# A change to a kernel

A Trainium2 kernel in raw Bass. Each change is traced through the code before it is run; then its result is given, and at the end why.

## The inputs

From the reference program:

~~~python
kernel_name = 'mk_seq_preln_d1_jaxref_r2_5c68e9'
_drawn_inputs = setup_inputs
def setup_inputs(seed: int=0):
    np.random.seed(seed)
    _w = jnp.asarray
    def _L0_attn_setup():
        import jax, jax.numpy as jnp
        import numpy as np
        import math
        B, N, E, D = (4, 4096, 512, 64)
        key = jax.random.key(seed)
        kx, kq, kk, kv, ko = jax.random.split(key, 5)
        x = jax.random.normal(kx, (B, N, E), dtype=jnp.float32)
        wq = jnp.sign(jax.random.normal(kq, (D, E), dtype=jnp.float32)) / math.sqrt(E)
        wk = jnp.sign(jax.random.normal(kk, (D, E), dtype=jnp.float32)) / math.sqrt(E)
        wv = jnp.sign(jax.random.normal(kv, (D, E), dtype=jnp.float32)) / math.sqrt(E)
        wo = jnp.sign(jax.random.normal(ko, (E, D), dtype=jnp.float32)) / math.sqrt(D)
        return {'x': x, 'wq': wq, 'wk': wk, 'wv': wv, 'wo': wo}
    _L0_attn_in = _L0_attn_setup()
    def _L0_ffn_setup():
        import jax, jax.numpy as jnp
        import numpy as np
        EPS = 1e-06
        SINKHORN_ITERS = 8
        def _sinkhorn(logits, num_iters=SINKHORN_ITERS, eps=EPS):
            t = jnp.log(jnp.clip(logits, eps, None))
            for _ in range(num_iters):
                t = t - jax.nn.logsumexp(t, axis=-2, keepdims=True)
                t = t - jax.nn.logsumexp(t, axis=-1, keepdims=True)
            return jnp.exp(t)
        key = jax.random.key(seed)
        k1, k2, k3 = jax.random.split(key, 3)
        b, n, d, e, h = (4, 2048, 512, 8, 1)
        x = jax.random.normal(k1, (b, n, d), dtype=jnp.float32)
        gate_w = jax.random.normal(k2, (h, d, e), dtype=jnp.float32) * d ** (-0.5)
        experts = jax.random.normal(k3, (e, d, d), dtype=jnp.float32) * d ** (-0.5)
        return {'x': x, 'gate_w': gate_w, 'experts': experts}
    _L0_ffn_in = _L0_ffn_setup()
    _d = {'L0_attn_x': _L0_attn_in['x'], 'L0_attn_wq': _L0_attn_in['wq'], 'L0_attn_wk': _L0_attn_in['wk'], 'L0_attn_wv': _L0_attn_in['wv'], 'L0_attn_wo': _L0_attn_in['wo'], 'L0_ffn_gate_w': _L0_ffn_in['gate_w'], 'L0_ffn_experts': _L0_ffn_in['experts']}
    _x0 = _d['L0_attn_x']
    _d['L0_attn_x'] = jax.random.normal(jax.random.fold_in(jax.random.key(seed), 1), (8, 4096, 512), dtype=_x0.dtype)
    del _x0
    return _d
def setup_inputs(seed=0):
    import zlib
    import numpy as np
    out = dict(_drawn_inputs(seed))
    spreads = {}
    factors = {'L0_ffn_gate_w': 32.529, 'L0_ffn_experts': 31.91}
    for name, (base, spread) in spreads.items():
        noise = np.random.default_rng([zlib.crc32(name.encode()), seed]).standard_normal(out[name].shape)
        drawn = base * np.exp(spread * noise) if base else spread * noise
        out[name] = jnp.asarray(drawn.astype(out[name].dtype))
    for name, factor in factors.items():
        out[name] = (out[name] * factor).astype(out[name].dtype)
    return out
~~~

## The kernel

This version passes the check below. Parts that the changes do not touch are left out, as marked.

~~~python
from contextlib import ExitStack
def linear_attention_moe_kernel(nc, x, wq, wk, wv, wo, gate_w, experts, out):
    import concourse.bass as bass
    from concourse import mybir
    F32, F16, I32 = mybir.dt.float32, mybir.dt.float16, mybir.dt.int32
    ALU, ACT, AX = mybir.AluOpType, mybir.ActivationFunctionType, mybir.AxisListType
    P = 128
    B, N, E = x.shape
    D = wq.shape[0]
    X = experts.shape[0]
    CH = E // P
    TB = N // P
    K = B * TB
    GT = 4
    NPAIR = K // 2
    PB = TB // 2
    LAG = PB + 2
    RING = PB + 8
    CAP = N // X
    LN_EPS, CLIP_EPS, ITERS = 1e-5, 1e-6, 8
    OUT_SCALE = (3.0 / D) ** 0.5
    SY, SW, SQ, SGATE, SLOG, SX = 64.0, 256.0, 64.0, 16.0, 1.0 / 16, 16.0
    NC = 3 * D + X
    NA2 = X + 1
    QKV0 = NA2 + X
    LW = 2 * (NA2 + X)
    RB = 6
    AHEAD = 8
    TILES = -(-(K + X) // (RB * AHEAD)) * RB * AHEAD
    TABLE = TILES + AHEAD
    WIN = CAP // P + 1
    WX = WIN * X
    HT = TB // 2
    ROUNDS, SB = ITERS, 4
    BITS, BB = 30, 6
    SLOPE = 4.0
    NA = HT * P // 2
    EMPTY = float(1 << 20)
    ctx = ExitStack()
    with ctx:
        def sb(name, shape, dt):
            return ctx.enter_context(nc.sbuf_tensor(name, shape, dt))
        def pb(name, shape, dt):
            return ctx.enter_context(nc.psum_tensor(name, shape, dt))
        def sem(name):
            return ctx.enter_context(nc.semaphore(name))
        big = sb("big", [P, RING * 2 * E], F32)
        xr = big[:, :].rearrange("p (l t e) -> p l t e", l=RING, t=2)
        HE = X * CH * E // 2
# ... lines 50 to 58 left out
        y_w = sb("y_pair", [P, GT * E], F32)
        y_hi = y_w[:, 0:GT * E // 2].bitcast(F16).rearrange("p (i e) -> p i e", i=GT)
        y_lo = y_w[:, GT * E // 2:].bitcast(F16).rearrange("p (i e) -> p i e", i=GT)
        qkv = sb("qkv", [P, 2, 2, 3, 2, D], F16)
        w_hi = sb("w_hi", [P, CH, NC + X], F16)
        w_lo = sb("w_lo", [P, CH, NC + X], F16)
        woT = sb("woT", [P, E + NA2], F32)
        en = sb("en", [P, 2, D], F32)
        en_half = sb("en_half", [P, D], F32)
        g_hi = sb("g_hi", [P, 2, E + NA2], F16)
        g_lo = sb("g_lo", [P, 2, E + NA2], F16)
        ident = sb("ident", [P, P], F32)
        ident16 = sb("ident16", [P, P], F16)
        zero16 = sb("zero16", [P, P], F16)
        nid16 = sb("nid16", [P, P], F16)
        stats = sb("stats", [P, 2, GT, 6], F32)
        mv = sb("mv", [P, 2, GT, 2], F32)
        mvx = sb("mvx", [P, K, 2], F32)
        ssq1 = sb("ssq1", [P, K], F32)
        squares = sb("squares", [P, GT, E], F16)
        vpe = sb("vpe", [P, GT], F32)
        rstd = sb("rstd", [P, GT], F32)
        rs = sb("rs", [P, 2, 2], F32)
        nm = sb("nm", [P, 2, 2], F32)
        vpx = sb("vpx", [P, 2, 2], F32)
        nmr = sb("nmr", [P, 2, GT], F32)
        mhalf = sb("mhalf", [P, GT], F32)
        eps_s = sb("eps_s", [P, 1], F32)
        eps_1 = sb("eps_1", [P, 1], F32)
        LG = max((NPAIR + LAG) * LW + 2 * X, (2 * P + 6 * WX) * HT // 2)
        lg = sb("lg", [P, LG], F32)
        lgp = lg[:, 0:(NPAIR + LAG) * LW].rearrange("p (s c) -> p s c", c=LW)
        bank = [pb(f"bank{i}", [P, 512], F32) for i in range(2)]
        q_banks = pb("q_banks", [P, 3 * 512], F32)
        bank += [q_banks[:, i * 512:(i + 1) * 512] for i in range(3)]
        bank += [pb(f"bank{i}", [P, 512], F32) for i in range(5, 8)]
        p_xT, p_qkv, p_out, p_en, p_qT = bank[0:2], bank[2:4], bank[4:6], bank[6], bank[7]
        p_qT16 = p_qT[:, 0:P].bitcast(F16)
        sd = big[:, 8 * E:]
        wall = sd[0:D, 0:3 * E].rearrange("p (m e) -> p m e", m=3)
        wod = sd[:, 3 * E:4 * E].rearrange("p (c r d) -> p c r d", c=CH, r=2)
        gw = sd[:, 4 * E:4 * E + CH * X].rearrange("p (c j) -> p c j", c=CH)
        gwc = sd[:, 5 * E:5 * E + CH * X].rearrange("p (c j) -> p c j", c=CH)
        inv_e = sb("inv_e", [P, P], F32)
        BX, KX = B * X, K * X
        gates = sb("gates", [P, KX], F32)
        work_a = sb("work_a", [P, KX], F32)
        work_b, work_c = qT_w[:, 0:KX], qT_w[:, KX:2 * KX]
        g_halves = gates[:, :].rearrange("p (b h t j) -> p h t b j", b=B, h=2, t=HT)
        g_order = work_a[:, :].rearrange("p (t h b j) -> p t h b j", t=HT, h=2, b=B)
        gT = y_w[0:2 * BX, 0:HT * P]
        sd0 = sb("sd0", [P, K], F32)
        r1 = sb("r1", [P, K], F32)
        y0_w = y0[:, :, :].rearrange("p i e -> p (i e)")
        row, row_r = y0_w[:, 0:K], y0_w[:, K:2 * K]
        pos_i, lo_i, hi_i = (y0_w[:, (2 + i) * K:(3 + i) * K].bitcast(I32) for i in range(3))
        m_max, lo16, hi16 = (y0_w[:, 5 * K + i * K // 2:5 * K + (i + 1) * K // 2].bitcast(F16) for i in range(3))
        var1 = y0_w[:, 7 * K:8 * K]
# ... lines 117 to 148 left out
        before = sb("before", [P, P], F32)
# ... lines 150 to 193 left out
        s_y = sem("y_done")
        s_T = sem("y_transposed")
        s_hi = sem("y_high_part_done")
        s_lo = sem("y_rest_done")
        s_qkv = sem("qkv_done")
        s_ql = sem("qkv_rest_done")
# ... lines 200 to 257 left out
            def __init__(self, eng, sem):
                self.eng, self.sem, self.n = eng, sem, 0
            def __call__(self, ins, rounds=0):
                self.n += 1
                ins.then_inc(self.sem, 1)
                self.eng.wait_ge(self.sem, rounds + self.n)
                self.eng.nop(nofuse=True)
        def by_tile(a):
            return a.rearrange("p (b t j) -> p b t j", b=B, j=X)
        def to_tiles(a):
            return a.rearrange("p (b j) -> p b j", b=B).unsqueeze(2).to_broadcast([P, B, TB, X])
# ... lines 269 to 276 left out
            def load(q):
                sp.dma_start(xr[:, q % RING], x_v[q // PB, q % PB]).then_inc(s_ld[q % 4], 16)
            def stored(m):
                sp.wait_ge(s_st[m % 2], (m // 2 + 1) * 16)
# ... lines 281 to 304 left out
        def _(pool):
            count = [0]
            def link(ins, others=0):
                count[0] += 1 + others
                ins.then_inc(s_pool, 1)
                pool.wait_ge(s_pool, count[0])
            nc.gpsimd.memset(mhalf[:, :], -0.5)
            nc.gpsimd.memset(zero16[:, :], 0.0)
            nc.gpsimd.memset(inv_e[:, :], 1.0 / E)
            nc.gpsimd.memset(ident16[:, :], 0.0)
            nc.gpsimd.memset(nid16[:, :], 0.0)
            link(nc.gpsimd.memset(ident[:, :], 0.0))
            for m, v in ((ident, 1.0), (ident16, 1.0), (nid16, -1.0 / SX)):
                pool.affine_select(out=m[:, :], in_=m[:, :], compare_op=ALU.not_equal, fill=v, base=0,
                                   pattern=[[-1, P]], channel_multiplier=1).then_inc(s_const, 1)
            def normalise(q):
                h = q % 2
                v, m, r = vpx[:, h], nm[:, h], rs[:, h]
                pool.wait_ge(s_mv, 2 * q + 2)
                nc.gpsimd.tensor_scalar(v, mvx[:, 2 * q:2 * q + 2, 1], LN_EPS, SY ** -2, ALU.add, ALU.mult).then_inc(s_pool, 1)
                link(nc.gpsimd.tensor_scalar(m, mvx[:, 2 * q:2 * q + 2, 0], -1.0, None, ALU.mult), 1)
                link(nc.gpsimd.tensor_tensor(r, v, mhalf[:, 0:2], ALU.pow))
                for i in range(2):
                    k = 2 * q + i
                    if k >= 4:
                        pool.wait_ge(s_T, k - 3)
                    nc.gpsimd.tensor_scalar(y0[:, k % 4], xr[:, q % RING, i], m[:, i:i + 1], r[:, i:i + 1],
                                            ALU.add, ALU.mult).then_inc(s_y, 1)
                nc.gpsimd.tensor_tensor(sd0[:, 2 * q:2 * q + 2], v, r, ALU.mult).then_inc(s_sd, 1)
            nc.gpsimd.memset(one1[:, :], 1.0)
            nc.gpsimd.memset(eps_s[:, :], LN_EPS * SY ** -2)
            nc.gpsimd.memset(eps_1[:, :], LN_EPS)
            nc.gpsimd.memset(ones1[:, :], 1.0)
            I = dict(allow_small_or_imprecise_dtypes=True)
            nc.gpsimd.iota(win_x[:, :], [[P * WIN, X]], base=0, channel_multiplier=0, **I)
            nc.gpsimd.iota(iota_t[:, :], [[1, TABLE]], base=0, channel_multiplier=0, **I)
            nc.gpsimd.iota(iota_c[:, :, :], [[1, WX], [0, HT]], base=0, channel_multiplier=0, **I)
            nc.gpsimd.iota(tok_a[:, :], [[P, B]], base=0, channel_multiplier=1, **I)
            nc.gpsimd.iota(tok_b[:, :], [[1, TB]], base=1, channel_multiplier=0, **I)
            nc.gpsimd.iota(win_f[:, :], [[-WIN, X]], base=0, channel_multiplier=1, **I)
            for r in range(BITS):
                nc.gpsimd.memset(bits_f[:, r:r + 1], float(1 << (BITS - 1 - r)))
                nc.gpsimd.memset(bits_2f[:, r:r + 1], float((1 << (BITS - 1 - r)) | (1 << (BITS - 1 - r)) // 2))
            nc.gpsimd.memset(bits_f[:, BITS:BITS + 1], 0.0)
            nc.gpsimd.memset(mask_a[:, :], 1.0)
            nc.gpsimd.memset(mask_b[:, :], 1.0)
            nc.gpsimd.memset(pair[:, :], 0.0)
            nc.gpsimd.memset(quarter[:, :], 1.0 / SLOPE)
            nc.gpsimd.memset(before[:, :], 1.0).then_inc(s_const2, 1)
            pool.wait_ge(s_const2, 1)
            pool.affine_select(out=before[:, :], in_=before[:, :], compare_op=ALU.is_gt, fill=0.0, base=0,
# ... lines 356 to 393 left out
            def scatter(i):
                pool.indirect_dma_start(rows, bass.IndirectOffsetOnAxis(ap=idx_s[:, i:i + 1], axis=0), yo[:, i], None,
                                        bounds_check=B * N - 1, oob_is_err=False).then_inc(s_sc[i], 16)
# ... lines 397 to 402 left out
            def gather(j):
                pool.indirect_dma_start(xg[:, j], None, rows,
                                        bass.IndirectOffsetOnAxis(ap=idx_g[:, j:j + 1], axis=0),
                                        bounds_check=B * N - 1, oob_is_err=False).then_inc(s_ga[j], 16)
# ... lines 407 to 424 left out
                                pool.nop()
                            pool.nop()
                with pool.Else():
                    pool.nop()
                pool.nop()
            for i in range(4):
                pool.wait_ge(s_sc[i], nq * 16 + 16)
                pool.nop(nofuse=True)
            for j in range(AHEAD):
                pool.wait_ge(s_ga[j], (nq + (1 - j // 4)) // 2 * 16 + 16)
                pool.nop(nofuse=True)
        @block.scalar
        def _(act):
            for h in range(2):
                act.wait_ge(s_setup_pe, h + 1)
                for c in range(2):
                    ins = nc.scalar.activation(w_hi[:, 2 * h + c, X:NC], bank[h][:, c * 3 * D:(c + 1) * 3 * D],
                                               ACT.Copy, scale=SW)
                ins.then_inc(s_setup_a, 1)
            nc.scalar.activation(w_hi[:, :, NC:NC + X], gw, ACT.Copy, scale=SGATE)
            nc.scalar.activation(w_hi[:, :, 0:X], gw, ACT.Copy, scale=SGATE).then_inc(s_setup_a, 1)
            act.wait_ge(s_setup_pe, 3)
            nc.scalar.activation(woT[:, 0:E], bank[2][:, :], ACT.Copy).then_inc(s_setup_a, 1)
            act.wait_ge(s_setup_pe, 5)
            nc.scalar.activation(woT[:, E:E + NA2], bank[4][:, 0:NA2], ACT.Copy).then_inc(s_setup_a, 1)
            def high(q, i):
                k = 2 * q + i
                act.wait_ge(s_T, k + 1)
                nc.scalar.activation(y_hi[:, k % 4], p_xT[i][:, :], ACT.Copy).then_inc(s_hi, 1)
            def square(m, i):
                k = 2 * m + i
                act.wait_ge(s_x1, k + 1)
                if k >= 4:
                    act.wait_ge(s_sq, k - 3)
                nc.scalar.activation(squares[:, k % 4], xr[:, m % RING, i], ACT.Square, bias=mvx[:, k, 0:1], scale=-1.0,
                                     accum_out=ssq1[:, k:k + 1]).then_inc(s_sq, 1)
            def qkv_high(s):
                act.wait_ge(s_qkv, s + 1)
                nc.scalar.activation(qkv[:, s % 2, :, :, 0, :].rearrange("p t m d -> p (t m) d"),
                                     p_qkv[s % 2][:, QKV0:QKV0 + 6 * D].rearrange("p (m d) -> p m d", m=6),
                                     ACT.Copy, scale=SQ / (SY * SW))
            def logits(s, a1, a2):
                act.wait_ge(s_qkv, s + 1)
                first, w = (0, NA2 + X) if a1 and a2 else (NA2, X) if a1 else (0, NA2)
                step = (QKV0 + 6 * D if a1 else NA2 + 2 * NC) - first
                src = q_banks[:, (s % 2) * 512 + first:(s % 2) * 512 + first + 2 * step]
                place = s * LW + first
                gap = w if a1 else NA2 + 2 * X
                dst = lg[:, place:place + 2 * gap]
                nc.scalar.activation(dst.rearrange("p (i c) -> p i c", i=2)[:, :, 0:w],
                                     src.rearrange("p (i c) -> p i c", i=2)[:, :, 0:w], ACT.Copy).then_inc(s_lg, 1)
            def g_high(b, s):
                act.wait_ge(s_g, b + 1)
                nc.scalar.activation(g_hi[:, b % 2, E:E + NA2], p_qkv[(s + 1) % 2][:, 0:NA2], ACT.Copy,
                                     scale=OUT_SCALE * SLOG / (SQ * SQ)).then_inc(s_gh, 1)
                nc.scalar.activation(g_hi[:, b % 2, 0:E], p_out[0][:, :], ACT.Copy, scale=OUT_SCALE / (SQ * SQ)).then_inc(s_gh, 1)
            def copy_qT(s):
                act.wait_ge(s_qt, s + 1)
                nc.scalar.activation(qT[:, s % RING].rearrange("p t n -> p (t n)"), p_qT16, ACT.Copy).then_inc(s_qc, 1)
            high(0, 0)
            high(0, 1)
            for s in range(NPAIR + LAG):
                m = s - LAG
                a1, a2 = s < NPAIR, m >= 0
                if s + 1 < NPAIR:
                    high(s + 1, 0)
                if a2:
                    square(m, 0)
                if a1:
                    qkv_high(s)
                logits(s, a1, a2)
                if s % PB == 1 and PB < s <= NPAIR + 1:
                    g_high(s // PB - 1, s)
                if s + 1 < NPAIR:
                    high(s + 1, 1)
                if 0 < s <= NPAIR:
                    copy_qT(s - 1)
                if a2:
                    square(m, 1)
            act.wait_ge(s_var1, 1)
            nc.scalar.activation(var1, var1, ACT.Sqrt, bias=eps_1[:, :]).then_inc(s_sd1, 1)
            def expert_high(j):
                act.wait_ge(s_ex[j % 4], 16 * (j // 4 + 1))
                nc.scalar.activation(e_hi[:, j], e_f[:, j % 4], ACT.Copy, scale=SX).then_inc(s_eh, 1)
            def expert_rest(j):
                for c in range(CH):
                    act.wait_ge(s_ep, j * CH + c + 1)
                    nc.scalar.activation(e_lo[:, j, c], bank[6 + c % 2][:, :], ACT.Copy, scale=SX).then_inc(s_el, 1)
            expert_high(0)
            expert_high(1)
            for j in range(X - 1):
                expert_rest(j)
                if j + 2 < X:
                    expert_high(j + 2)
            act.wait_ge(s_gates, 1)
            for q in range(4):
                for h in range(2):
                    t = slice(q * HT // 4, (q + 1) * HT // 4)
                    ins = nc.scalar.activation(g_order[:, t, h], g_halves[:, h, t], ACT.Copy)
                ins.then_inc(s_go, 1)
            for q in range(4):
                act.wait_ge(s_gt, q + 1)
                w = HT * P // 4
                nc.scalar.activation(gT[:, q * w:(q + 1) * w], bank[1 + q][0:2 * BX, 0:w], ACT.Copy).then_inc(s_gc, 1)
            act.wait_ge(s_gc, 4)
            junk_a = qT_w[0:2 * BX, KX:KX + NA // 2].bitcast(F16)
# ... lines 531 to 538 left out
            with act.Fori(0, B) as b:
                for h in range(2):
                    act.wait_ge(s_eq, b * 2 + h + 1)
                    act.wait_ge(s_list, b * 2 + h + 1)
                    act.nop(nofuse=True)
                    nc.scalar.activation(oh_w[:, h, 0], eq_w[:, h], ACT.Copy, scale=tok_a[:, bass.ds(b, 1)]).then_inc(s_ea, 1)
                act.wait_ge(s_list, b * 2 + 4)
                act.nop(nofuse=True)
                nc.scalar.activation(win_list[0:2 * WX, bass.ds(b, 1)], bank[1][0:2 * WX, 0:P], ACT.Copy).then_inc(s_wl, 1)
            act.wait_ge(s_table, 3)
            nq = act.value_load(nq_i[0:1, 0:1], min_val=1, max_val=TILES // 4)
            def row_high(i, n):
                act.wait_ge(s_fT, n + 1)
                nc.scalar.activation(y_hi[:, i], p_xT[i % 2][:, :], ACT.Copy).then_inc(s_fhi, 1)
            def row_sd(i, n):
                act.wait_ge(s_fmv, n + 1)
                act.nop(nofuse=True)
                nc.scalar.activation(vpe[:, i:i + 1], mv[:, 0, i, 1:2], ACT.Sqrt, bias=eps_s[:, :],
                                     scale=SY ** -2).then_inc(s_fsd, 1)
            def row_y(i, j, n):
                act.wait_ge(s_frs, n + 1)
                act.nop(nofuse=True)
                nc.scalar.activation(y0[:, i], xg[:, j], ACT.Identity, bias=nmr[:, 0, i:i + 1],
                                     scale=rstd[:, i:i + 1]).then_inc(s_fy, 1)
            nc.scalar.activation(idx_g[:, :], table[:, 0:AHEAD], ACT.Copy).then_inc(s_idx, 1)
            row_sd(0, 0)
            row_sd(1, 1)
# ... lines 566 to 572 left out
            with act.Fori(0, TILES // (AHEAD * RB)) as block_of_rounds:
                with act.If(block_of_rounds * (2 * RB) < nq):
                    with act.Fori(0, RB) as r_in_block:
                        r = block_of_rounds * RB + r_in_block
                        for h in range(2):
                            with act.If(r * 2 + h < nq):
                                for i in range(4):
# ... lines 580 to 586 left out
                                    act.nop(nofuse=True)
                                    nc.scalar.activation(idx_g[:, j:j + 1], table[:, bass.ds(n + AHEAD, 1)], ACT.Copy)
                                    nc.scalar.activation(idx_s[:, i:i + 1], table[:, bass.ds(n, 1)], ACT.Copy).then_inc(s_idx, 1)
                            with act.Else():
                                act.nop()
# ... lines 592 to 594 left out
                act.nop()
        @block.vector
        def _(dve):
            for h in range(2):
                dve.wait_ge(s_setup_a, h + 1)
                for c in range(2):
                    ins = nc.vector.scalar_tensor_tensor(
                        w_lo[:, 2 * h + c, X:NC], bank[h][:, c * 3 * D:(c + 1) * 3 * D], SW,
                        w_hi[:, 2 * h + c, X:NC], ALU.mult, ALU.subtract)
                ins.then_inc(s_setup_v, 1)
            dve.wait_ge(s_setup_a, 3)
            for f in (0, NC):
                nc.vector.scalar_tensor_tensor(w_lo[:, :, f:f + X], gw, SGATE, w_hi[:, :, f:f + X],
                                               ALU.mult, ALU.subtract)
            dve.wait_ge(s_setup_pe, 4)
            nc.vector.tensor_tensor(gwc, gw, bank[3][:, 0:X].unsqueeze(1).to_broadcast([P, CH, X]),
                                    ALU.subtract).then_inc(s_setup_v, 1)
            def x_stats(q, i):
                k = 2 * q + i
                if i == 0:
                    dve.wait_ge(s_ld[q % 4], (q // 4 + 1) * 16)
                nc.vector.bn_stats(stats[:, q % 2, i], xr[:, q % RING, i]).then_inc(s_bn, 1)
            def x_moments(q):
                for i in range(2):
                    dve.wait_ge(s_bn, 2 * q + i + 1)
                    nc.vector.bn_aggr(mvx[:, 2 * q + i], stats[:, q % 2, i]).then_inc(s_mv, 1)
            def rest(q, i):
                k = 2 * q + i
                dve.wait_ge(s_hi, k + 1)
                nc.vector.tensor_tensor(y_lo[:, k % 4], p_xT[i][:, :], y_hi[:, k % 4], ALU.subtract).then_inc(s_lo, 1)
            def qkv_rest(s):
                dve.wait_ge(s_lg, s + 1)
                nc.vector.scalar_tensor_tensor(qkv[:, s % 2, :, :, 1, :].rearrange("p t m d -> p (t m) d"),
                                               p_qkv[s % 2][:, QKV0:QKV0 + 6 * D].rearrange("p (m d) -> p m d", m=6),
                                               SQ / (SY * SW), qkv[:, s % 2, :, :, 0, :].rearrange("p t m d -> p (t m) d"),
                                               ALU.mult, ALU.subtract).then_inc(s_ql, 1)
            def add(m, i):
                dve.wait_ge(s_o, 2 * m + i + 1)
                nc.vector.scalar_tensor_tensor(xr[:, m % RING, i], p_out[i][:, :], 1.0 / SQ, xr[:, m % RING, i],
                                               ALU.mult, ALU.add).then_inc(s_x1, 1)
            def energy(b):
                dve.wait_ge(s_en, b + 1)
                nc.vector.tensor_copy(en_half[:, :], p_en[:, 0:D]).then_inc(s_half, 1)
                dve.wait_ge(s_half, b + 1)
                nc.vector.tensor_tensor(en[:, :, :], p_en[:, D:2 * D].unsqueeze(1).to_broadcast([P, 2, D]),
                                        en_half[:, :].unsqueeze(1).to_broadcast([P, 2, D]), ALU.add).then_inc(s_ec, 1)
            def g_rest(b, s):
                dve.wait_ge(s_gh, 2 * b + 1)
                nc.vector.scalar_tensor_tensor(g_lo[:, b % 2, E:E + NA2], p_qkv[(s + 1) % 2][:, 0:NA2],
                                               OUT_SCALE * SLOG / (SQ * SQ), g_hi[:, b % 2, E:E + NA2],
                                               ALU.mult, ALU.subtract).then_inc(s_g9, 1)
                dve.wait_ge(s_gh, 2 * b + 2)
                nc.vector.scalar_tensor_tensor(g_lo[:, b % 2, 0:E], p_out[0][:, :], OUT_SCALE / (SQ * SQ),
                                               g_hi[:, b % 2, 0:E], ALU.mult, ALU.subtract).then_inc(s_gl, 1)
            for q in range(3):
                for i in range(2):
                    x_stats(q, i)
                x_moments(q)
            rest(0, 0)
            rest(0, 1)
            for s in range(NPAIR + LAG):
                m = s - LAG
                g_step = s % PB == 1 and PB < s <= NPAIR + 1
                if g_step:
                    energy(s // PB - 1)
                if m >= 0:
                    add(m, 0)
                if s + 1 < NPAIR:
                    rest(s + 1, 0)
                if s + 3 < NPAIR:
                    x_stats(s + 3, 0)
                if m >= 0:
                    add(m, 1)
                if s < NPAIR:
                    qkv_rest(s)
                if g_step:
                    g_rest(s // PB - 1, s)
                if s + 1 < NPAIR:
                    rest(s + 1, 1)
                if s + 3 < NPAIR:
                    x_stats(s + 3, 1)
                    x_moments(s + 3)
            chain = Chain(dve, s_dve)
            V = nc.vector
            A, Bw, Cw = work_a[:, :], work_b, work_c
            G = gates[:, :]
            def tiles(a):
                return a.rearrange("p (k j) -> p k j", j=X)
            def rows_(a):
                return a.unsqueeze(2).to_broadcast([P, K, X])
            def by_expert(a):
                return a.rearrange("p (b j t) -> p b j t", b=B, j=X)
            def sums(a):
                return V.tensor_reduce(part[:, :].rearrange("p (b j) -> p b j", b=B), by_expert(a), AX.X, ALU.add)
            G2 = Bw
            total = bank[0][:, 0:BX]
            def by_pair(a):
                return a.rearrange("p (s i) -> p s i", i=2)
            mean_o = lgp[:, LAG:LAG + NPAIR, X:LW:LW // 2 + X]
            dve.wait_ge(s_sq, K)
            dve.wait_ge(s_lg, NPAIR + LAG)
            chain(V.scalar_tensor_tensor(by_pair(var1), mean_o, (SQ * SLOG) ** -2, mean_o, ALU.mult, ALU.mult))
            V.scalar_tensor_tensor(var1, ssq1[:, :], 1.0 / E, var1, ALU.mult, ALU.subtract).then_inc(s_var1, 1)
            dve.wait_ge(s_sd, NPAIR)
            chain(V.tensor_tensor(A.rearrange("p (s i j) -> p s i j", i=2, j=X),
                                  lgp[:, 0:NPAIR, NA2:NA2 + 2 * X].rearrange("p s (i j) -> p s i j", i=2),
                                  by_pair(sd0[:, :]).unsqueeze(3).to_broadcast([P, NPAIR, 2, X]), ALU.mult))
# ... lines 702 to 770 left out
            def by_row(a):
                return a.rearrange("p (b t j) -> p b j t", b=B, j=X)
            def rows3(a):
                return a.rearrange("p (b j t) -> p b j t", b=B, j=X)
            def rows2(a):
                return a.rearrange("p (r t) -> p r t", t=TB)
            def of_row(a):
                return a.unsqueeze(2).to_broadcast([P, BX, TB])
            def of_row3(a):
                return a.rearrange("p (b j) -> p b j", b=B).unsqueeze(3).to_broadcast([P, B, X, TB])
            def f16(a):
                b = a.bitcast(F16)
                return b[:, 0:KX], b[:, KX:2 * KX]
            def starts(scan):
                ends = rows2(scan)[:, :, TB - 1]
                V.tensor_copy(prev[:, 1:BX], ends[:, 0:BX - 1])
                chain(V.memset(prev[:, 0:1], 0.0))
                chain(V.tensor_tensor(part[:, :], ends, prev[:, :], ALU.subtract))
                V.engine_nop().then_inc(s_part, 1)
            (above, equal), (prefix, low), (flag, chosen) = f16(Bw), f16(Cw), f16(A)
# ... lines 791 to 799 left out
            dve.wait_ge(s_sum, ROUNDS + 1)
            chain(V.tensor_tensor(lim[:, :], lim[:, :], total, ALU.subtract))
            chain(V.tensor_tensor(rows2(low), rows2(prefix), of_row(lim[:, :]), ALU.is_lt))
            chain(V.tensor_tensor(low, low, equal, ALU.mult))
# ... lines 804 to 816 left out
            def xb(a):
                return a[:, :].rearrange("p (j b) -> p j b", j=X)
            V.tensor_reduce(tot[:, :], counts, AX.X, ALU.add)
            chain(V.tensor_copy(xb(sel), counts))
            chain(V.tensor_tensor_scan(excl[:, :], one1[:, :].to_broadcast([P, BX]), sel[:, :], 0.0, ALU.mult, ALU.add))
            chain(V.tensor_tensor(excl[:, :], excl[:, :], sel[:, :], ALU.subtract))
            chain(V.tensor_scalar(nt_i[:, :], tot[:, :], P - 1.0, None, ALU.add))
            chain(V.tensor_single_scalar(nt_i[:, :], nt_i[:, :], 7, ALU.arith_shift_right))
            chain(V.tensor_copy(nt_f[:, :], nt_i[:, :]))
            chain(V.tensor_tensor_scan(cum[:, :], one1[:, :].to_broadcast([P, X]), nt_f[:, :], 0.0, ALU.mult, ALU.add))
            chain(V.tensor_tensor(start[:, :], cum[:, :], nt_f[:, :], ALU.subtract))
            chain(V.tensor_scalar(nq_i[:, :], cum[:, X - 1:X], 1.0, 3.0, ALU.max, ALU.add))
            V.tensor_single_scalar(nq_i[:, :], nq_i[:, :], 2, ALU.arith_shift_right).then_inc(s_table, 1)
            chain(V.scalar_tensor_tensor(corr[:, :], start[:, :], float(P), xb(excl)[:, :, 0], ALU.mult, ALU.subtract))
            chain(V.tensor_tensor(xb(base_i), xb(excl), corr[:, :].unsqueeze(2).to_broadcast([P, X, B]), ALU.add))
            V.tensor_single_scalar(tile_i[:, :], base_i[:, :], 7, ALU.arith_shift_right)
            chain(V.tensor_single_scalar(off_i[:, :], base_i[:, :], P - 1, ALU.bitwise_and))
            V.tensor_copy(tile_f[:, :], tile_i[:, :])
            chain(V.tensor_tensor(xb(off_f), xb(off_i), win_x[:, :].unsqueeze(2).to_broadcast([P, X, B]), ALU.add))
            chain(V.tensor_tensor(lim[:, :], bank[0][:, 0:BX], prev[:, :], ALU.subtract))
            chain(V.tensor_tensor(lim[:, :].rearrange("p (b j) -> p j b", b=B), lim[:, :].rearrange("p (b j) -> p j b", b=B),
                                  xb(off_f), ALU.add))
# ... lines 839 to 870 left out
            def row_stats(n, j, r):
                i = j % 4
                dve.wait_ge(s_ga[j], r * 16 + 16)
                dve.nop(nofuse=True)
                V.bn_stats(stats[:, 0, i], xg[:, j]).then_inc(s_fbn, 1)
                dve.wait_ge(s_fbn, n + 1)
                dve.nop(nofuse=True)
                V.bn_aggr(mv[:, 0, i], stats[:, 0, i]).then_inc(s_fmv, 1)
            def row_rstd(n, i):
                dve.wait_ge(s_fsd, n + 1)
                V.reciprocal(rstd[:, i:i + 1], vpe[:, i:i + 1]).then_inc(s_frc, 1)
                dve.wait_ge(s_frc, n + 1)
                V.scalar_tensor_tensor(nmr[:, 0, i:i + 1], mv[:, 0, i, 0:1], -1.0, rstd[:, i:i + 1],
                                       ALU.mult, ALU.mult).then_inc(s_frs, 1)
            def row_rest(i, n):
                dve.wait_ge(s_fhi, n + 1)
                V.tensor_tensor(y_lo[:, i], p_xT[i % 2][:, :], y_hi[:, i], ALU.subtract).then_inc(s_flo, 1)
            row_stats(0, 0, 0)
            row_stats(1, 1, 0)
# ... lines 890 to 919 left out
        def _(pe):
# ... lines 921 to 925 left out
                    for m in range(3):
                        ins = nc.tensor.transpose(bank[h][:, c * 3 * D + m * D:c * 3 * D + (m + 1) * D],
                                                  wall[:, m, (2 * h + c) * P:(2 * h + c + 1) * P], ident[0:D, 0:D])
                ins.then_inc(s_setup_pe, 1)
            for c in range(CH):
                ins = nc.tensor.transpose(bank[2][:, c * P:(c + 1) * P], wod[:, c].rearrange("p r d -> p (r d)"),
                                          ident[:, :])
            ins.then_inc(s_setup_pe, 1)
            for c in range(CH):
                ins = nc.tensor.matmul(bank[3][:, 0:X], inv_e[:, :], gw[:, c], start=c == 0, stop=c == CH - 1)
            ins.then_inc(s_setup_pe, 1)
            pe.wait_ge(s_setup_v, 3)
            for c in range(CH):
                nc.tensor.matmul(bank[4][:, 0:X], wod[:, c].rearrange("p r d -> p (r d)"), gwc[:, c],
                                 start=c == 0, stop=c == CH - 1)
            for c in range(CH):
                ins = nc.tensor.matmul(bank[4][:, X:NA2], wod[:, c].rearrange("p r d -> p (r d)"), inv_e[:, 0:1],
                                       start=c == 0, stop=c == CH - 1)
            ins.then_inc(s_setup_pe, 1)
            pe.wait_ge(s_setup_a, 5)
            def transpose(q, i):
                k = 2 * q + i
                pe.wait_ge(s_y, k + 1)
                for c in range(CH):
                    ins = nc.tensor.transpose(p_xT[i][:, c * P:(c + 1) * P], y0[:, k % 4, c * P:(c + 1) * P], ident[:, :])
                ins.then_inc(s_T, 1)
            def project(s, i):
                k = 2 * s + i
                if i == 0 and s >= 2:
                    pe.wait_ge(s_lg, s - 1)
                    pe.wait_ge(s_ql, s - 1)
                pe.wait_ge(s_lo, k + 1)
                o = p_qkv[s % 2][:, NA2 + i * NC:NA2 + (i + 1) * NC]
                w = slice(i * X, i * X + NC)
                for c in range(CH):
                    f = slice(c * P, (c + 1) * P)
                    nc.tensor.matmul(o, y_hi[:, k % 4, f], w_hi[:, c, w], start=c == 0, stop=False)
                    nc.tensor.matmul(o, y_hi[:, k % 4, f], w_lo[:, c, w], start=False, stop=False)
                    ins = nc.tensor.matmul(o, y_lo[:, k % 4, f], w_hi[:, c, w], start=False, stop=c == CH - 1)
                return ins
            def logits2(s, m, i):
                b = m // PB
                if m % PB == 0 and i == 0:
                    pe.wait_ge(s_gl, b + 1)
                if s >= NPAIR and i == 0:
                    pe.wait_ge(s_lg, s - 1)
                    pe.wait_ge(s_ql, min(s - 1, NPAIR))
                o = p_qkv[s % 2][:, i * (NA2 + 2 * NC):i * (NA2 + 2 * NC) + NA2]
                for g, start in ((g_hi, True), (g_lo, False)):
                    ins = nc.tensor.matmul(o, qT[:, m % RING, i], g[:, b % 2, E:E + NA2], start=start, stop=not start)
                return ins
            def attend(m, i):
                b = m // PB
                if m > 0:
                    pe.wait_ge(s_x1, 2 * m + i - 1)
                for g, start in ((g_hi, True), (g_lo, False)):
                    ins = nc.tensor.matmul(p_out[i][:, :], qT[:, m % RING, i], g[:, b % 2, 0:E], start=start, stop=not start)
                ins.then_inc(s_o, 1)
            def g_product(b, s):
                m = s - LAG
                pe.wait_ge(s_ec, b + 1)
                pe.wait_ge(s_lg, s)
                pe.wait_ge(s_ql, min(s, NPAIR))
                if m >= 0:
                    pe.wait_ge(s_x1, 2 * m + 1)
                en_w = en[:, :, :].rearrange("p r d -> p (r d)")
                nc.tensor.matmul(p_qkv[(s + 1) % 2][:, 0:NA2], en_w, woT[:, E:E + NA2], start=True, stop=True)
                nc.tensor.matmul(p_out[0][:, :], en_w, woT[:, 0:E], start=True, stop=True).then_inc(s_g, 1)
            def energy_and_qT(q):
                first, last = q % PB == 0, q % PB == PB - 1
                pe.wait_ge(s_ql, q + 1)
                if q > 0:
                    pe.wait_ge(s_qc, q)
                for i in range(2):
                    ins = nc.tensor.transpose(p_qT16[:, i * P:(i + 1) * P], qkv[:, q % 2, i, 0].rearrange("p a d -> p (a d)"),
                                              ident16[:, :])
                ins.then_inc(s_qt, 1)
                if first and q > 0:
                    pe.wait_ge(s_ec, q // PB)
                for i in range(2):
                    ins = nc.tensor.matmul(p_en[:, 0:P], qkv[:, q % 2, i, 2].rearrange("p a d -> p (a d)"),
                                           qkv[:, q % 2, i, 1].rearrange("p a d -> p (a d)"), start=first and i == 0,
                                           stop=last and i == 1)
                if last:
                    ins.then_inc(s_en, 1)
            transpose(0, 0)
            transpose(0, 1)
            for s in range(NPAIR + LAG):
                m = s - LAG
                a1, a2 = s < NPAIR, m >= 0
                g_step = s % PB == 1 and PB < s <= NPAIR + 1
                if s % PB == 2 and PB < s <= NPAIR + 2:
                    pe.wait_ge(s_g9, s // PB)
                for i in range(2):
                    if a1:
                        ins = project(s, i)
                    if a2:
                        ins = logits2(s, m, i)
                    if i == 1:
                        ins.then_inc(s_qkv, 1)
                        if g_step:
                            g_product(s // PB - 1, s)
                    if a2:
                        attend(m, i)
                    if s + 1 < NPAIR:
                        transpose(s + 1, i)
                if 0 < s <= NPAIR:
                    energy_and_qT(s - 1)
            def expert_rest(j):
                pe.wait_ge(s_eh, j + 1)
                pe.wait_ge(s_ex[j % 4], 16 * (j // 4 + 1))
                for c in range(CH):
                    if j * CH + c >= 2:
                        pe.wait_ge(s_el, j * CH + c - 1)
                    p_ex = bank[6 + c % 2][:, :]
                    nc.tensor.matmul(p_ex, ident[:, :], e_f[:, j % 4, c], start=True, stop=False)
                    nc.tensor.matmul(p_ex, nid16[:, :], e_hi[:, j, c], start=False, stop=True).then_inc(s_ep, 1)
            for r in range(ROUNDS):
                pe.wait_ge(s_part, r + 1)
                nc.tensor.matmul(bank[0][:, 0:BX], ones1[:, :], part[:, :], start=True, stop=True).then_inc(s_sum, 1)
                if r > 0:
                    expert_rest(r - 1)
            for t in range(HT):
                q, c = t // (HT // 4), t % (HT // 4)
                if c == 0:
                    pe.wait_ge(s_go, q + 1)
                ins = nc.tensor.transpose(bank[1 + q][0:2 * BX, c * P:(c + 1) * P],
                                          g_order[:, t].rearrange("p h b j -> p (h b j)"), ident[:, :])
                if c == HT // 4 - 1:
                    ins.then_inc(s_gt, 1)
            T2 = 2 * BX
            pe.wait_ge(s_const2, 4)
            def half_above(step):
                pe.wait_ge(s_cand, step)
                pe.nop(nofuse=True)
                nc.tensor.matmul(bank[5][0:T2, 0:1], pair[0:T2, 0:T2], quarter[0:T2], start=True, stop=False)
# ... lines 1062 to 1104 left out
            def row_transpose(i, n):
                pe.wait_ge(s_fy, n + 1)
                for c in range(CH):
                    ins = nc.tensor.transpose(p_xT[i % 2][:, c * P:(c + 1) * P], y0[:, i, c * P:(c + 1) * P], ident[:, :])
                ins.then_inc(s_fT, 1)
            row_transpose(0, 0)
            row_transpose(1, 1)
            with pe.Fori(0, TILES // (AHEAD * RB)) as block_of_rounds:
                with pe.If(block_of_rounds * (2 * RB) < nq):
                    with pe.Fori(0, RB) as r_in_block:
                        r = block_of_rounds * RB + r_in_block
                        for h in range(2):
                            with pe.If(r * 2 + h < nq):
                                for i in range(4):
# ... lines 1119 to 1124 left out
                                    for c in range(CH):
                                        f = slice(c * P, (c + 1) * P)
                                        nc.tensor.matmul(p_out[i % 2][:, :], y_hi[:, i, f], e_hi[:, j, c], start=c == 0, stop=False)
                                        nc.tensor.matmul(p_out[i % 2][:, :], y_hi[:, i, f], e_lo[:, j, c], start=False, stop=False)
                                        ins = nc.tensor.matmul(p_out[i % 2][:, :], y_lo[:, i, f], e_hi[:, j, c], start=False,
                                                               stop=c == CH - 1)
                                    ins.then_inc(s_fmm, 1)
# ... lines 1132 to 1137 left out
_INS = ["L0_attn_x", "L0_attn_wq", "L0_attn_wk", "L0_attn_wv", "L0_attn_wo", "L0_ffn_gate_w", "L0_ffn_experts"]
def kernel(**inputs):
# ... lines 1140 to 1145 left out
    for name in _INS:
        a = _np.ascontiguousarray(inputs[name])
        arrays[f"in_{name}_dram"] = a
        args.append(nc.dram_tensor(f"in_{name}_dram", a.shape, _mybir.dt.from_np(a.dtype), kind="ExternalInput").ap())
    shape = inputs["L0_attn_x"].shape
    args.append(nc.dram_tensor("out_0_dram", shape, _mybir.dt.float32, kind="ExternalOutput").ap())
# ... lines 1152 to 1155 left out
~~~

## The check

Each version is built for the chip and then run in the instruction-level simulator with its race detector on. The run must end, and the outputs must be finite and agree with the reference within bounds. A version can fail by a data race, a semaphore race, a deadlock, NaN or inf, wrong values, a read of memory that it has not written, or a refusal by the build. The simulator fills memory that was never written with NaN and refuses most reads of bytes that still belong to an earlier tile. The race detector takes semaphore waits and drains, with what follows from them, as order. Queue order serves between TensorE's matmuls and transposes, except in the row-tile case below; on another engine it does not order a compute instruction's write after an earlier compute instruction's read, whatever the distance. It also counts as data races, when nothing orders them, two engines on one PSUM bank and 32-partition quadrant, reads included; two matmuls from different row tiles of one tiling mode into one bank and quadrant; and two Pool instructions in which different Q7 cores both read or both write the same 16 partitions, the cores being counted from each operand's start partition. A wait on an engine's compute instruction covers its earlier compute instructions. Most reads of SBUF or PSUM bytes last written under another tensor's name are refused, padding included.

## Change 1, to the kernel above

~~~diff
--- before.py
+++ after.py
@@ -88,7 +88,8 @@
         LG = max((NPAIR + LAG) * LW + 2 * X, (2 * P + 6 * WX) * HT // 2)
         lg = sb("lg", [P, LG], F32)
         lgp = lg[:, 0:(NPAIR + LAG) * LW].rearrange("p (s c) -> p s c", c=LW)
-        bank = [pb(f"bank{i}", [P, 512], F32) for i in range(2)]
+        x_banks = pb("x_banks", [P, 2 * 512], F32)
+        bank = [x_banks[:, i * 512:(i + 1) * 512] for i in range(2)]
         q_banks = pb("q_banks", [P, 3 * 512], F32)
         bank += [q_banks[:, i * 512:(i + 1) * 512] for i in range(3)]
         bank += [pb(f"bank{i}", [P, 512], F32) for i in range(5, 8)]
@@ -327,7 +328,7 @@
                 for i in range(2):
                     k = 2 * q + i
                     if k >= 4:
-                        pool.wait_ge(s_T, k - 3)
+                        pool.wait_ge(s_T, q - 1)
                     nc.gpsimd.tensor_scalar(y0[:, k % 4], xr[:, q % RING, i], m[:, i:i + 1], r[:, i:i + 1],
                                             ALU.add, ALU.mult).then_inc(s_y, 1)
                 nc.gpsimd.tensor_tensor(sd0[:, 2 * q:2 * q + 2], v, r, ALU.mult).then_inc(s_sd, 1)
@@ -447,10 +448,10 @@
             nc.scalar.activation(woT[:, 0:E], bank[2][:, :], ACT.Copy).then_inc(s_setup_a, 1)
             act.wait_ge(s_setup_pe, 5)
             nc.scalar.activation(woT[:, E:E + NA2], bank[4][:, 0:NA2], ACT.Copy).then_inc(s_setup_a, 1)
-            def high(q, i):
-                k = 2 * q + i
-                act.wait_ge(s_T, k + 1)
-                nc.scalar.activation(y_hi[:, k % 4], p_xT[i][:, :], ACT.Copy).then_inc(s_hi, 1)
+            def high(q):
+                act.wait_ge(s_T, q + 1)
+                nc.scalar.activation(y_hi[:, 2 * q % 4:2 * q % 4 + 2].rearrange("p i e -> p (i e)"), x_banks[:, :],
+                                     ACT.Copy).then_inc(s_hi, 1)
             def square(m, i):
                 k = 2 * m + i
                 act.wait_ge(s_x1, k + 1)
@@ -481,26 +482,25 @@
             def copy_qT(s):
                 act.wait_ge(s_qt, s + 1)
                 nc.scalar.activation(qT[:, s % RING].rearrange("p t n -> p (t n)"), p_qT16, ACT.Copy).then_inc(s_qc, 1)
-            high(0, 0)
-            high(0, 1)
+            high(0)
             for s in range(NPAIR + LAG):
                 m = s - LAG
                 a1, a2 = s < NPAIR, m >= 0
+                if 1 < s <= NPAIR + 1:
+                    copy_qT(s - 2)
+                if m > 0:
+                    square(m - 1, 0)
                 if s + 1 < NPAIR:
-                    high(s + 1, 0)
-                if a2:
-                    square(m, 0)
+                    high(s + 1)
+                if m > 0:
+                    square(m - 1, 1)
                 if a1:
                     qkv_high(s)
                 logits(s, a1, a2)
                 if s % PB == 1 and PB < s <= NPAIR + 1:
                     g_high(s // PB - 1, s)
-                if s + 1 < NPAIR:
-                    high(s + 1, 1)
-                if 0 < s <= NPAIR:
-                    copy_qT(s - 1)
-                if a2:
-                    square(m, 1)
+            for i in range(2):
+                square(NPAIR - 1, i)
             act.wait_ge(s_var1, 1)
             nc.scalar.activation(var1, var1, ACT.Sqrt, bias=eps_1[:, :]).then_inc(s_sd1, 1)
             def expert_high(j):
@@ -618,10 +618,11 @@
                 for i in range(2):
                     dve.wait_ge(s_bn, 2 * q + i + 1)
                     nc.vector.bn_aggr(mvx[:, 2 * q + i], stats[:, q % 2, i]).then_inc(s_mv, 1)
-            def rest(q, i):
-                k = 2 * q + i
-                dve.wait_ge(s_hi, k + 1)
-                nc.vector.tensor_tensor(y_lo[:, k % 4], p_xT[i][:, :], y_hi[:, k % 4], ALU.subtract).then_inc(s_lo, 1)
+            def rest(q):
+                i = slice(2 * q % 4, 2 * q % 4 + 2)
+                dve.wait_ge(s_hi, q + 1)
+                nc.vector.tensor_tensor(y_lo[:, i].rearrange("p i e -> p (i e)"), x_banks[:, :],
+                                        y_hi[:, i].rearrange("p i e -> p (i e)"), ALU.subtract).then_inc(s_lo, 1)
             def qkv_rest(s):
                 dve.wait_ge(s_lg, s + 1)
                 nc.vector.scalar_tensor_tensor(qkv[:, s % 2, :, :, 1, :].rearrange("p t m d -> p (t m) d"),
@@ -650,30 +651,27 @@
                 for i in range(2):
                     x_stats(q, i)
                 x_moments(q)
-            rest(0, 0)
-            rest(0, 1)
+            rest(0)
             for s in range(NPAIR + LAG):
                 m = s - LAG
                 g_step = s % PB == 1 and PB < s <= NPAIR + 1
                 if g_step:
                     energy(s // PB - 1)
+                if m > 0:
+                    add(m - 1, 1)
+                if s + 3 < NPAIR:
+                    x_stats(s + 3, 0)
+                    x_stats(s + 3, 1)
+                    x_moments(s + 3)
+                if s + 1 < NPAIR:
+                    rest(s + 1)
                 if m >= 0:
                     add(m, 0)
-                if s + 1 < NPAIR:
-                    rest(s + 1, 0)
-                if s + 3 < NPAIR:
-                    x_stats(s + 3, 0)
-                if m >= 0:
-                    add(m, 1)
                 if s < NPAIR:
                     qkv_rest(s)
                 if g_step:
                     g_rest(s // PB - 1, s)
-                if s + 1 < NPAIR:
-                    rest(s + 1, 1)
-                if s + 3 < NPAIR:
-                    x_stats(s + 3, 1)
-                    x_moments(s + 3)
+            add(NPAIR - 1, 1)
             chain = Chain(dve, s_dve)
             V = nc.vector
             A, Bw, Cw = work_a[:, :], work_b, work_c
@@ -948,13 +946,14 @@
                 pe.wait_ge(s_y, k + 1)
                 for c in range(CH):
                     ins = nc.tensor.transpose(p_xT[i][:, c * P:(c + 1) * P], y0[:, k % 4, c * P:(c + 1) * P], ident[:, :])
-                ins.then_inc(s_T, 1)
+                if i == 1:
+                    ins.then_inc(s_T, 1)
             def project(s, i):
                 k = 2 * s + i
                 if i == 0 and s >= 2:
                     pe.wait_ge(s_lg, s - 1)
                     pe.wait_ge(s_ql, s - 1)
-                pe.wait_ge(s_lo, k + 1)
+                pe.wait_ge(s_lo, s + 1)
                 o = p_qkv[s % 2][:, NA2 + i * NC:NA2 + (i + 1) * NC]
                 w = slice(i * X, i * X + NC)
                 for c in range(CH):
@@ -1016,6 +1015,10 @@
                 g_step = s % PB == 1 and PB < s <= NPAIR + 1
                 if s % PB == 2 and PB < s <= NPAIR + 2:
                     pe.wait_ge(s_g9, s // PB)
+                if s + 1 < NPAIR:
+                    pe.wait_ge(s_lo, s + 1)
+                    for i in range(2):
+                        transpose(s + 1, i)
                 for i in range(2):
                     if a1:
                         ins = project(s, i)
@@ -1027,8 +1030,6 @@
                             g_product(s // PB - 1, s)
                     if a2:
                         attend(m, i)
-                    if s + 1 < NPAIR:
-                        transpose(s + 1, i)
                 if 0 < s <= NPAIR:
                     energy_and_qT(s - 1)
             def expert_rest(j):
~~~

### Trace

1. Hunks, in order.
- Banks 0 and 1 become slices of one PSUM tensor `x_banks` `[P, 1024]`.
- Pool's wait before reusing a `y0` slot goes from `s_T >= k - 3` to `s_T >= q - 1`.
- `high(q)` handles a whole pair in one ACT instruction, with one `s_hi` increment per pair.
- The ACT loop moves `copy_qT` one step later, and both `square` calls to step m+LAG+1. Two squares follow the loop.
- `rest(q)` is one DVE instruction per pair, with one `s_lo` per pair.
- The DVE loop moves `add(·,1)` to the next step and puts the stats and `rest(s+1)` before `add(m,0)`. One add follows the loop.
- `transpose` increments `s_T` only at i = 1; `project` waits `s_lo >= s + 1`.
- PE transposes of pair s+1 move to the front of step s, behind a new `s_lo >= s + 1` wait.

2. Constants: B=8, TB=32, K=256, NPAIR=128, PB=16, LAG=18, RING=24, GT=4. The loop has 146 steps.

3. Are the new operands legal? ACT reads `x_banks[:, :]`, 1024 fp32 per partition across two banks. The Trainium skill's advanced-details page says one instruction may read several PSUM banks. DVE's `rest` has one PSUM input and one SBUF input, with f16 output to SBUF. `2 * q % 4` is 0 or 2, so slices 0:2 and 2:4 of `y_hi` merge contiguously. Each transpose still writes inside one bank. The PSUM total stays at eight banks: 2+3+3.

4. Counts. `s_T` after pair p is p+1. Pool at q=2 writes slots 0 and 1, last read by pair 0's transposes, and waits `s_T >= 1`. At q=127 it waits 126, which is pair 125. `high(127)` waits 128; `rest(127)` waits `s_hi` 128; `project(127,·)` waits `s_lo` 128. All are reached exactly. `s_y` stays per tile, and transposes wait k+1.

5. Can x_banks be overwritten too early? PE at step s waits `s_lo >= s + 1`, so `rest(s)` has read both banks, and `rest(s)` itself waited on `high(s)`. Step 0 waits on `rest(0)` before transposing pair 1. Before pair 0, `pe.wait_ge(s_setup_v, 3)` and `pe.wait_ge(s_setup_a, 5)` cover the setup readers. ACT and DVE never share these banks at once in this loop, because `rest` follows `s_hi`, and the next `high` waits on `s_T` from transposes issued behind `s_lo`.

6. Do `y_hi` and `y_lo` survive their readers? `high(s+1)` overwrites the slots of pair s-1. Its readers are `project(s-1)` on PE and `rest(s-1)` on DVE. `high` waits `s_T >= s + 2`, set by transposes issued after `project(s-1)`; the skill's TensorE page has matmuls completing in program order. The same PE stream passed `s_lo >= s + 1`, covering `rest(s-1)`. The chain also orders the write against `high(s-1)`. `rest(s+1)` inherits it through `s_hi`.

7. Deadlock at step 0? PE: transposes 0, then `s_lo >= 1`. ACT `high(0)` needs `s_T` 1; DVE `rest(0)` needs `s_hi` 1. PE then transposes pair 1 (stats came in the prologue), and `project(0)` runs. ACT `high(1)`, `qkv_high(0)`, `logits(0)` follow; DVE does `rest(1)`, then `qkv_rest(0)`. It advances.

8. Middle trip s=40, m=22. ACT: `copy_qT(38)` needs `s_qt` 39, from PE step 39. `square(21,0)` needs `add(21,0)`, DVE step 39. `high(41)` needs the transposes at the front of PE step 40. `square(21,1)` needs `add(21,1)`, at the start of DVE step 40, which needs `attend(21,1)`, PE step 39. DVE then does stats 43 and `rest(41)`; `add(22,0)` needs `attend(22,0)`, PE step 40. PE reaches it needing only `s_lg` 39, `s_ql` 39 and `s_x1 >= 43` (`add(21,0)`). `attend(22,1)` needs `s_x1 >= 44`, `add(21,1)`, at the top of DVE step 40. `energy_and_qT(39)` needs `s_ql` 40 from DVE step 39 and `s_qc` 39 from `copy_qT(38)`. Every edge points backwards in time.

9. The g step s=49 (b=2, m=31). Does `g_product` wait for something behind it? It wants `s_x1 >= 63`, which is `add(31,0)`, after `rest(50)` in DVE step 49. That needs `high(50)`, fed by transposes already issued at the front of PE step 49, and `attend(31,0)`, issued at i=0 before `g_product`. `s_ec` 3 comes from `energy(2)` at the top of the DVE step, on `s_en` from PE step 48. `g_rest` needs `qkv_rest(49)`, on `logits(49)`, on `s_qkv` raised before `g_product`. PE step 50 waits `s_g9` 3 before its transposes, and `g_rest` is then free. No cycle. At s=17, m=-1, so the `s_x1` wait is absent.

10. `p_out[0]` after the g step: `attend(32,0)` at s=50 follows `logits2` with `s_gl >= 3`, so ACT's and DVE's reads are finished. `p_out[1]` at `attend(32,1)` waits `s_x1 >= 64`, `add(31,1)`. The delayed add remains ordered.

11. `p_qT` and `qT`. `energy_and_qT(q)` waits `s_qc >= q`, so the later copy is still awaited before bank 7 is rewritten. `copy_qT(127)` happens at s=129, within the range; pair 127's logits are at s=145. Afterwards PE's `expert_rest(0)` writes banks 6 and 7 behind `s_eh`, an ACT increment after every copy.

12. `stats` reuse on DVE: `x_stats(q)` rewrites the bytes `x_moments(q-2)` read. `x_moments(q-1)` waited on `s_bn` of pair q-1's bn_stats, issued after those reads. Covered in the new order. `squares` keeps its `s_sq >= k - 3` wait.

13. Ring loads. Most of SP's program is left out. Pair s+3 lands in the slot of pair m-3, whose add and squares are done by step s-2. Nothing printed makes the load need pair m. A gate on pair m-1 would also clear: `add(m-1,1)` precedes `x_stats(s+3,0)`, and `square(m-1,1)` does not wait for those stats.

14. Tail. The loop does adds up to (127,0) and squares up to pair 126; `add(NPAIR - 1, 1)` precedes the chain, and ACT's two final squares need `s_x1` 255 and 256. DVE then waits `s_sq` 256. The `y0`, `qT_w` and `y_w` reuse comes behind `s_lg` 146 and DVE's own waits. Left-out lines may mention `s_T`, `s_hi` or `s_lo`; nothing printed in the later phase does, it uses the `s_f*` family.

15. Values are unaltered: same operands, with each sum in its former order. Weighing: the riskiest new access is the transpose of pair s+1 into `x_banks` ahead of `project(s)`, closed by `pe.wait_ge(s_lo, s + 1)`. No cycle or unordered pair emerged. Forecast: it should pass, with the unseen SP waits as the residual risk.

Verdict before the run: it passes the check (chance of passing: 84 in 100).

### Result

The version passed the check. It also gave the right result on a Trainium2 chip.

## Why change 1 passed

A near version deadlocked:

~~~text
DeadlockException: Deadlock detected!
simulate(): machine quiescent with 33 timeline(s) still parked — deadlock:
  core 0 I-1330: parked on SemWait { wait: SyncWait { sync_type: semaphore, id: 112, ant_name: Some("x_moments_done"), wait_mode: sem_ge_imm, wait_value: Some(76), wait_reg: None }, receive_overhead_ns: 35 }
  core 0 I-191: parked on SemWait { wait: SyncWait { sync_type: semaphore, id: 131, ant_name: Some("x1_done"), wait_mode: sem_ge_imm, wait_value: Some(32), wait_reg: None }, receive_overhead_ns: 0 }
[cut]
~~~

From that version to this one:

~~~diff
--- before.py
+++ after.py
@@ -487,6 +487,6 @@
                 m = s - LAG
                 a1, a2 = s < NPAIR, m >= 0
-                if 0 < s <= NPAIR:
-                    copy_qT(s - 1)
+                if 1 < s <= NPAIR + 1:
+                    copy_qT(s - 2)
                 if m > 0:
                     square(m - 1, 0)
~~~

The easiest break was a wait cycle at a g step. The near version put `copy_qT(s - 1)` at the head of ACT's step.

Take s = 33, where m = 15:
- `copy_qT(32)` needs `s_qt` 33, which `energy_and_qT(32)` raises at the end of PE step 33.
- Before that, PE meets `g_product(1, 33)`, whose `pe.wait_ge(s_x1, 2 * m + 1)` asks for 31, `add(15, 0)`.
- DVE issues that add after `rest(34)`, which waits for `high(34)`.
- ACT's `high(34)` stands behind `copy_qT(32)`. The circle closes.

Step 17 escapes, since m is -1 there. In steps outside the g steps the only add of the same DVE step that PE asks for is `add(m - 1, 1)`, in `attend(m, 1)`, and DVE issues it ahead of `rest(s + 1)`.

The message fits. Pool wants `x_moments_done` 76, the moments of pair 37, which DVE issues in step 34. `x1_done` 32 is `add(15,1)`, also step 34; I-191 is likely a store in left-out SP code. The printed part does not show ACT's and PE's waits.

`copy_qT(s - 2)` asks for `s_qt` 32, raised at the end of PE step 32, so `high(34)` can run. The rule comes from the code: instructions on an engine's stream wait in order, and the cross-engine waits must have no cycle.

The trace in hindsight. The forecast was right. Step 9 decided it: it took a g step, s = 49, and traced `s_x1` 63 back to `high(50)`. It left out the `copy_qT(47)` queued ahead of that on ACT, which needs `s_qt` 48 from PE step 48; this is what the near version got wrong. Step 8 checked that copy's lag, but at s = 40, not a g step.

Step 8 is false in "needing only `s_lg` 39, `s_ql` 39 and `s_x1 >= 43`": PE also waits there for `s_lo` 41 and, for pair 41's transposes, `s_y` up to 84. Both come from earlier steps, so no cycle follows.

Steps 13 and 14 rested partly on left-out lines; the pass settles those doubts for the simulator, and the chip run gave the right result.

To carry over. When a wait is moved to the front of one engine's loop step, trace the step in which another engine has an extra wait (here the `g_product` step with m at least 0), listing every instruction queued ahead of the one that must run.
